# A change to a kernel

A Trainium2 kernel in raw Bass. Each change is traced through the code before it is run; then its result is given, and at the end why.

## The inputs

From the reference program:

~~~python
kernel_name = 'mk_adj_resnorm_d2_adj_r2_3f2e95'
~~~

The reference program's inputs, by name, type and shape:

~~~text
x: float32 [64, 128, 384]
adj: float32 [64, 128, 128]
L0_gnn_Wl: float32 [2, 384, 384]
L0_gnn_bl: float32 [2, 384]
L0_gnn_Ws: float32 [2, 384, 384]
L0_gnn_bs: float32 [2, 384]
L0_gnn_Wr: float32 [2, 384, 384]
L0_gnn_br: float32 [2, 384]
L0_gnn_ln_w: float32 [2, 384]
L0_gnn_ln_b: float32 [2, 384]
L1_gnn_wq: float32 [384, 384]
L1_gnn_bq: float32 [384]
L1_gnn_wk: float32 [384, 384]
L1_gnn_bk: float32 [384]
L1_gnn_wv: float32 [384, 384]
L1_gnn_bv: float32 [384]
L1_gnn_wo: float32 [384, 384]
L1_gnn_bo: float32 [384]
L1_gnn_w1: float32 [384, 1536]
L1_gnn_b1: float32 [1536]
L1_gnn_w2: float32 [1536, 384]
L1_gnn_b2: float32 [384]
L1_gnn_alpha1: float32 [384]
L1_gnn_gamma1: float32 [384]
L1_gnn_alpha2: float32 [384]
L1_gnn_gamma2: float32 [384]
~~~

## The kernel

This version passes the check below. Parts that the changes do not touch are left out, as marked.

~~~python
from contextlib import ExitStack
import concourse.bass as bass
from concourse import mybir
ALU = mybir.AluOpType
ACT = mybir.ActivationFunctionType
# ... lines 6 to 12 stand in the diff
    LN_EPS_OUT = 1e-5
    ATTN_EPS = 1e-10
    TEMPER_INV = float(D) ** -0.5
    RING = 4
    L, R, SELF = 0, 1, 2
    GAIN, SHIFT = 3, 4
    with ExitStack() as ctx:
        def sb(name, shape, dt=F32):
            return ctx.enter_context(nc.sbuf_tensor(name, shape, dt))
        def sem(name):
            return ctx.enter_context(nc.semaphore(name))
        masks = sb("a_masks", [128, 2, 128])
        w_raw = [sb(f"a_w_raw{m}", [128, KC * D]) for m in range(3)]
# ... lines 26 to 32 stand in the diff
        hT_lo = [sb(f"a_hT_lo{l}", [128, KC, 128], F32R) for l in range(N_LAYER)]
        neg_max = sb("a_neg_max", [128, 1])
        exp_bias = sb("a_exp_bias", [128, 1])
        expo = sb("a_expo", [128, S])
        z_sum = sb("a_z_sum", [128, 1])
        e_adj = sb("a_e_adj", [128, S])
# ... lines 39 to 41 left out
        attn = sb("a_attn", [128, 2, S])
        diag_scr = sb("a_diag_scr", [128, S])
# ... lines 44 to 61 left out
        mv2 = sb("a_mv2", [128, 2])
        var_eps2 = sb("a_var_eps2", [128, 1])
# ... lines 64 to 70 stand in the diff
        p_aT = bank("a_p_aT")
        p_T = bank("a_p_T")
        p_hl, p_hs, p_hr = bank("a_p_hl"), bank("a_p_hs"), bank("a_p_hr")
        p_ctx = [bank("a_p_ctx0"), bank("a_p_ctx1")]
        s_const = sem("s_const")
# ... lines 76 to 82 stand in the diff
        s_t_hi = sem("s_t_hi")
        s_t_lo = sem("s_t_lo")
# ... lines 85 to 114 left out
        s_y = sem("s_y")
# ... lines 116 to 119 left out
        s_centred2 = sem("s_centred2")
        s_rstd2 = sem("s_rstd2")
# ... lines 122 to 128 stand in the diff
            return i * (2 * RING) + (2 * off - 1 + layer)
        def wait(eng, s, value):
            if not isinstance(value, int) or value > 0:
                eng.wait_ge(s, value)
        def steps(eng, half):
# ... lines 134 to 137 left out
            with eng.Fori(0, n_batch // RING - 2) as i:
# ... lines 139 to 147 left out
        def three_passes(eng, out, a, b, start, stop):
            a_hi, a_lo = a
            b_hi, b_lo = b
            eng.matmul(out, a_hi, b_hi, start=start, stop=False)
            eng.matmul(out, a_hi, b_lo, start=False, stop=False)
            return eng.matmul(out, a_lo, b_hi, start=False, stop=stop)
        def flat(ap):
            return ap.rearrange("p a b -> p (a b)")
# ... lines 156 to 160 left out
        def piece(j):
            m, k = divmod(j, KC)
            hi, lo = (part[:, k, :] for part in w_split[m])
            raw = w_raw[m % 3][:, k * D:(k + 1) * D]
            if m < 2:
                DH = D // H
# ... lines 167 to 172 stand in the diff
            eng.tensor_tensor(lo, raw, hi.bitcast(F32), ALU.subtract).then_inc(s_alo[j % 2], 1)
        with nc.Block() as block:
            @block.sync
            def _(sp):
                sp.dma_start(x_in[0][:, :], x[0]).then_inc(s_in[0], 16)
                sp.dma_start(w_raw[L][:, :], w_gcn[0, L]).then_inc(s_wload[L], 16)
                sp.dma_start(adj_in[0][:, :], adj[0]).then_inc(s_in[0], 16)
                sp.dma_start(w_raw[R][:, :], w_gcn[0, R]).then_inc(s_wload[R], 16)
                sp.dma_start(rows[0][:, :, :], rows_gcn[0]).then_inc(s_rows[0], 16)
                sp.dma_start(w_raw[SELF][:, :], w_gcn[0, SELF]).then_inc(s_wload[SELF], 16)
                for t in range(1, RING):
# ... lines 184 to 194 stand in the diff
                    sp.dma_start(x1[t], x1_out[slot % 2][:, :]).then_inc(s_free[slot % 2], 16)
                with sp.Fori(0, n_batch // RING - 1) as i:
                    for slot in range(RING):
                        done = i * RING + slot
                        sp.wait_ge(s_y, done + 1)
                        sp.dma_start(x_in[slot][:, :], x[done + RING]).then_inc(s_in[slot], 16)
                        sp.dma_start(adj_in[slot][:, :], adj[done + RING]).then_inc(s_in[slot], 16)
                        store(done, i, slot)
                sp.wait_ge(s_alo[0], 2)
                sp.wait_ge(s_alo[1], 1)
# ... lines 205 to 212 stand in the diff
                pool.wait_ge(s_const, 1)
                pool.affine_select(out=masks[:, 0, :], in_=masks[:, 0, :], compare_op=ALU.is_gt, fill=0.0,
# ... lines 215 to 217 left out
                for s in range(2):
                    pool.memset(x1_out[s][:, :], 0.0).then_inc(s_free[s], 16)
                for parts in w_split[0:2]:
                    for part in parts:
                        pool.memset(part[:, :, :].bitcast(F32), 0.0).then_inc(s_const, 1)
                def norm_scale(q):
                    wait(pool, s_normed, q - 1)
                    pool.wait_ge(s_var, q)
                    pool.tensor_tensor(rstd[:, :], var_eps[:, :], exponent[:, :], ALU.pow).then_inc(s_rstd, 1)
# ... lines 227 to 229 left out
                def norm_shift(q, src, i, off):
                    if src == 0:
                        pool.wait_ge(s_t, q + 1)
                    else:
                        wait(pool, s_y, i * RING + (off - 2))
# ... lines 235 to 237 left out
                def residual_scale(n):
                    wait(pool, s_x1, n - 1)
                    pool.wait_ge(s_var2, n)
                    pool.tensor_tensor(rstd2[:, :], var_eps2[:, :], exponent[:, :], ALU.pow).then_inc(s_rstd2, 1)
                def transposed_lo(n, layer_to):
                    pool.wait_ge(s_t_hi, n + 1)
                    wait(pool, s_p_hs, buffers_free(n))
                    pool.tensor_tensor(flat(hT_lo[layer_to][:, :, :]), flat(hT[layer_to][:, :, :]),
                                       flat(hT_hi[layer_to][:, :, :].bitcast(F32)), ALU.subtract).then_inc(s_t_lo, 1)
                def half(i, off, layer):
                    q = half_no(i, off, layer)
                    static = isinstance(i, int)
                    t = RING * i + off if static else None
                    first = static and t == 0
                    last = static and t == n_batch
                    src = 0 if static and q == 1 else 1 if last else 1 - layer
                    no_next = static and layer == 1 and t == n_batch - 1
                    if last:
                        transposed_lo(q, 1)
                    if last or (layer == 0 and not (static and t < 3)):
                        residual_scale(i * RING + (off - 2))
                    if not first:
# ... lines 260 to 262 left out
                    pool.tensor_tensor(hl_lo[:, :], hl[:, :], hl_hi[:, :].bitcast(F32), ALU.subtract).then_inc(s_hl_lo, 1)
                    late = static and q == 1
                    if first:
                        transposed_lo(1, 0)
                    elif not (last or no_next or late):
                        transposed_lo(q + 1, 1 - layer)
# ... lines 269 to 278 stand in the diff
                    for j in pieces_of(i, off, layer):
                        if j % 2 == 0:
                            low_piece(pool, j)
                    if late:
                        transposed_lo(2, 1)
                transposed_lo(0, 0)
# ... lines 285 to 293 stand in the diff
            def _(act):
                def transposed(n, layer_to, relu):
                    act.wait_ge(s_t, n + 1)
                    wait(act, s_p_hs, buffers_free(n))
                    act.activation(flat(hT[layer_to][:, :, :]), p_T[:, 0:D],
# ... lines 299 to 306 stand in the diff
                    q = half_no(i, off, layer)
                    static = isinstance(i, int)
                    t = RING * i + off if static else None
                    first = static and t == 0
                    last = static and t == n_batch
                    no_next = static and layer == 1 and t == n_batch - 1
                    if last:
                        transposed(q, 1, True)
                    late = static and q == 1
                    act.wait_ge(s_bias_exp, q + 1)
                    wait(act, s_attn, q)
# ... lines 318 to 323 stand in the diff
                    act.wait_ge(s_hl, q + 1)
                    wait(act, s_ctx, q)
                    act.activation(hl_hi[:, :], hl[:, :], ACT.Copy).then_inc(s_hl_hi, 1)
                    act.wait_ge(s_aT, q + 1)
                    act.activation(flat(aT_hi[:, :, :]), p_aT[:, 0:2 * S], ACT.Copy).then_inc(s_aT_hi, 1)
# ... lines 329 to 335 stand in the diff
                        transposed(2, 1, True)
                    if last or (layer == 0 and not (static and t < 3)):
                        write_x1(i, off - 3)
                    for j in pieces_of(i, off, layer):
                        act.wait_ge(s_wload[j // KC % 3], 16 * (N_LAYER + 1 + j // (3 * KC)))
# ... lines 341 to 343 left out
                def norm_apply(q):
                    act.wait_ge(s_mean, q)
                    wait(act, s_scaled, q - 1)
                    act.activation(normed[:, :], ctx_s[:, :], ACT.Identity, bias=neg_mean[:, 0:1]).then_inc(s_centred, 1)
                    act.wait_ge(s_rstd, q)
                    act.wait_ge(s_centred, q)
                    act.activation(normed[:, :], normed[:, :], ACT.Copy, scale=rstd[:, 0:1]).then_inc(s_normed, 1)
                def write_x1(i, off):
# ... lines 352 to 354 left out
                    act.wait_ge(s_free[slot], i * (16 * RING // 2) + 16 * (off // 2 + 1))
                    act.activation(x1_out[slot][:, :], y_res[:, :], ACT.Identity, bias=neg_mean2[:, 0:1]).then_inc(s_centred2, 1)
                    act.wait_ge(s_rstd2, n)
# ... lines 358 to 367 stand in the diff
                def scores_max(q):
                    dve.wait_ge(s_u, q + 1)
                    wait(dve, s_exp, q)
                    dve.tensor_reduce(neg_max[:, :], p_u[:, 0:S], AX.X, ALU.max, negate=True).then_inc(s_max, 1)
# ... lines 372 to 390 left out
                def residual(n, slot):
                    wait(dve, s_centred2, n - 1)
                    dve.wait_ge(s_o, n)
                    dve.scalar_tensor_tensor(out=y_res[:, :], in0=o_nat[:, :], scalar=0.0, in1=x_in[slot][:, :],
                                             op0=ALU.max, op1=ALU.add).then_inc(s_y, 1)
                def residual_stats(n):
                    dve.wait_ge(s_y, n)
# ... lines 398 to 410 left out
                def half(i, off, layer):
                    q = half_no(i, off, layer)
                    static = isinstance(i, int)
                    t = RING * i + off if static else None
                    first = static and t == 0
                    last = static and t == n_batch
                    no_next = static and layer == 1 and t == n_batch - 1
                    slot = (off - layer) % RING
                    if first:
                        dve.wait_ge(s_rows[0], 16)
                    elif static and q == 2:
                        dve.wait_ge(s_rows[1], 16)
                    outer = last or (layer == 0 and not (static and t < 3))
                    if first:
# ... lines 425 to 430 left out
                    dve.scalar_tensor_tensor(out=e_adj[:, :], in0=expo[:, :], scalar=1.0, in1=adj_in[slot][:, :],
# ... lines 432 to 434 left out
                    if not first:
                        context_sum(q, 0 if last else layer)
# ... lines 437 to 441 left out
                    if not first:
# ... lines 443 to 445 left out
                    if not first:
# ... lines 447 to 449 left out
                    dve.scalar_tensor_tensor(out=attn[:, :, :], in0=e_adj[:, :].unsqueeze(1).broadcast_to([128, 2, S]),
                                             scalar=r_den[:, 0:1], in1=masks[:, :, :],
                                             op0=ALU.mult, op1=ALU.mult).then_inc(s_attn, 1)
                    with_bias(q, layer, L, p_hl, s_p_hl, hl, s_hl_lo, s_hl)
                    if not first:
                        norm_mean(q)
                    wait(dve, s_diag, q)
                    dve.scalar_tensor_tensor(out=diag_scr[:, :], in0=e_adj[:, :], scalar=r_den[:, 0:1], in1=ident[:, :],
                                             op0=ALU.mult, op1=ALU.mult, accum_out=diag[:, 0:1]).then_inc(s_diag, 1)
# ... lines 459 to 464 stand in the diff
                    dve.wait_ge(s_hr_hi, q + 1)
                    wait(dve, s_ctx, q)
                    dve.tensor_tensor(hr_lo[:, :], hr[:, :], hr_hi[:, :].bitcast(F32), ALU.subtract).then_inc(s_hr_lo, 1)
                    if layer == 1 and not last and not (static and t < 2):
                        residual(i * RING + (off - 1), (off - 2) % RING)
                    with_bias(q, layer, SELF, p_hs, s_p_hs, hs, s_ctx_s, s_hs)
# ... lines 471 to 482 stand in the diff
                    dve.wait_ge(s_stats2, n)
# ... lines 484 to 496 stand in the diff
            def _(pe):
                def transposes(n, src):
                    wait(pe, s_t_full, n)
                    for k in range(KC):
                        mm = pe.transpose(p_T[:, k * 128:(k + 1) * 128], src[:, k * 128:(k + 1) * 128], ident[:, :])
                    mm.then_inc(s_t, 1)
                def scores(q, layer):
                    pe.wait_ge(s_t_full, q + 1)
                    wait(pe, s_exp, q)
                    for k in range(KC):
                        mm = pe.matmul(p_u[:, 0:S], hT[layer][:, k, :], hT[layer][:, k, :], start=(k == 0), stop=(k == KC - 1))
                    mm.then_inc(s_u, 1)
                pe.wait_ge(s_in[0], 32)
                transposes(0, x_in[0])
                scores(0, 0)
                def half(i, off, layer):
                    q = half_no(i, off, layer)
                    static = isinstance(i, int)
                    t = RING * i + off if static else None
                    first = static and t == 0
                    last = static and t == n_batch
                    no_next = static and layer == 1 and t == n_batch - 1
# ... lines 519 to 525 stand in the diff
                        return mm
                    if last:
# ... lines 528 to 530 left out
                    def next_transposes():
                        if first:
                            pe.wait_ge(s_in[1], 32)
                            transposes(1, x_in[1])
                        elif last or no_next:
# ... lines 536 to 539 left out
                        else:
                            nxt = off + 1
                            pe.wait_ge(s_in[nxt % RING], i * 32 + 32 * (nxt // RING + 1))
                            transposes(q + 1, x_in[nxt % RING])
                    pe.wait_ge(s_t_lo, q + 1)
                    wait(pe, s_hl, q)
                    project(p_hl, L).then_inc(s_p_hl, 1)
                    late = static and q == 1
# ... lines 548 to 550 left out
                    project(p_hr, R).then_inc(s_p_hr, 1)
                    pe.wait_ge(s_attn, q + 1)
                    wait(pe, s_aT_lo, q)
                    for a in range(2):
                        mm = pe.transpose(p_aT[:, a * 128:(a + 1) * 128], attn[:, a, :], ident[:, :])
                    mm.then_inc(s_aT, 1)
                    wait(pe, s_hs, q)
                    project(p_hs, SELF).then_inc(s_p_hs, 1)
                    if late:
                        next_transposes()
                    if first:
                        scores(1, 0)
                    elif not (last or no_next):
# ... lines 564 to 568 left out
                    three_passes(pe, p_ctx[par][:, 0:D], (aT_hi[:, 0, :], aT_lo[:, 0, :]), (hl_hi[:, :], hl_lo[:, :]),
                                 True, False)
# ... lines 571 to 577 stand in the diff
    NCH = H * HP // 128
    GB = 4
    NT = GB * S
    RMS_EPS = 1e-6
    SCALE = float(DH) ** -0.5
    XR = 4
    PERIOD = 2 * GB
    with ExitStack() as ctx:
        def sb(name, shape, dt=F32):
            return ctx.enter_context(nc.sbuf_tensor(name, shape, dt))
        def sem(name):
            return ctx.enter_context(nc.semaphore(name))
        (wq_hi, wq_lo), (wk_hi, wk_lo), (wv_hi, wv_lo), (wo_hi, wo_lo) = w_split
        w1_hi, w1_lo = w1_split
# ... lines 592 to 598 stand in the diff
        xT_hi = [sb(f"b_xT_hi{p}", [128, KC, NT], F32R) for p in range(2)]
        xT_lo = [sb(f"b_xT_lo{p}", [128, KC, NT], F32R) for p in range(2)]
        q_sb, k_sb = ([sb(f"b_{a}{p}", [128, NT]) for p in range(2)] for a in "qk")
        v_sb = [sb(f"b_v{p}", [128, GB, D]) for p in range(2)]
        prob = [sb(f"b_prob{p}", [128, 2, GB, S]) for p in range(2)]
# ... lines 604 to 606 left out
        pT_sb = sb("b_pT_sb", [128, 2 * GB, S])
# ... lines 608 to 617 left out
        p_q = ctx.enter_context(nc.psum_tensor("b_p_q", [128, NT], F32))
        p_k = ctx.enter_context(nc.psum_tensor("b_p_k", [128, NT], F32))
        p_s = ctx.enter_context(nc.psum_tensor("b_p_s", [128, 2, GB, S], F32))
        p_pT = ctx.enter_context(nc.psum_tensor("b_p_pT", [128, 2 * GB, S], F32))
        p_c = ctx.enter_context(nc.psum_tensor("b_p_c", [128, 512], F32))
        p_m = ctx.enter_context(nc.psum_tensor("b_p_m", [128, 512], F32))
        s_const = sem("b_s_const")
# ... lines 625 to 631 stand in the diff
        s_q, s_q_sb = sem("b_s_q"), sem("b_s_q_sb")
        s_k, s_k_sb = sem("b_s_k"), sem("b_s_k_sb")
# ... lines 634 to 645 left out
        s_y, s_sq, s_ms, s_rms = sem("b_s_y"), sem("b_s_sq"), sem("b_s_ms"), sem("b_s_rms")
        s_z, s_x2 = sem("b_s_z"), sem("b_s_x2")
        s_store = [sem(f"b_s_store{s}") for s in range(2)]
        class Item:
            def __init__(self, i, off):
                self.i, self.off = i, off
                self.static = isinstance(i, int)
                self.no = i * PERIOD + off
                self.exists = not self.static or 0 <= self.no < n_batch
# ... lines 655 to 657 left out
            def plus(self, d):
                return Item(self.i, self.off + d)
            def over(self, m):
                return self.i * (PERIOD // m) + self.off // m
        def wait(eng, s, value):
            if not isinstance(value, int) or value > 0:
                eng.wait_ge(s, value)
        def flat(ap):
            return ap.rearrange("p a b -> p (a b)")
        def t_bank(j):
            if j.static and j.no < 5:
                return (p_c, flat(p_pT[:, 0:GB, :]), flat(p_pT[:, GB:2 * GB, :]), flat(p_s[:, 0, :, :]), p_c)[j.no]
            return p_m
        LEAD, TAIL = 5, 7
        def steps(eng, step):
            for n in range(-LEAD, PERIOD):
                step(Item(0, n))
            with eng.Fori(1, n_batch // PERIOD - 1) as i:
# ... lines 676 to 679 left out
        def three_passes(eng, out, a, b, start, stop):
            a_hi, a_lo = a
            b_hi, b_lo = b
            eng.matmul(out, a_hi, b_hi, start=start, stop=False)
            eng.matmul(out, a_hi, b_lo, start=False, stop=False)
            return eng.matmul(out, a_lo, b_hi, start=False, stop=stop)
        COLS = w1.shape[2] // NT
        N_PIECE = KC * COLS
        def w1_piece(j):
            k, c = divmod(j, COLS)
            c = slice(c * NT, (c + 1) * NT)
            return w1[k][:, c], w1_hi[:, k, c], w1_lo[:, k, c]
        def piece_at(n):
            j = n.no - (n_batch - PERIOD) if n.static else -1
            return j if 0 <= j < N_PIECE else None
# ... lines 695 to 716 stand in the diff
                    if j.exists:
                        wait(sp, s_xbo, j.no - 1)
                        sp.dma_start(x_res[j.odd][:, :], x1[j.no]).then_inc(s_xr[j.odd], 16)
                    j = n.plus(-7)
# ... lines 721 to 730 stand in the diff
                for s in range(2):
                    sp.wait_ge(s_store[s], 16 * (n_batch // 2))
            @block.gpsimd
            def _(pool):
                pool.memset(b_qk[:, :, :], 0.0).then_inc(s_const, 1)
                pool.wait_ge(s_small, 16 * 5)
                def step(n):
                    j = n.plus(-5)
                    if j.exists:
                        pool.wait_ge(s_xr[j.odd], j.over(2) * 16 + 16)
                        wait(pool, s_y, j.no - 1)
                        pool.tensor_tensor(x_bo[j.odd][:, :], x_res[j.odd][:, :], rows[:, 0, :],
                                           ALU.add).then_inc(s_xbo, 1)
                    j = n.plus(-6)
                    if j.exists:
                        pool.wait_ge(s_ms, j.no + 1)
                        pool.tensor_tensor(r_rms[:, :], mean_sq[:, :], exponent[:, :], ALU.pow).then_inc(s_rms, 1)
                        pool.wait_ge(s_z, j.no + 1)
                        wait(pool, s_store[j.odd], j.over(2) * 16)
                        pool.tensor_tensor(x2_out[j.odd][:, :], z[:, :], rows[:, 2, :], ALU.add).then_inc(s_x2, 1)
# ... lines 751 to 757 stand in the diff
                        wait(act, s_rsum, n.no - 1)
                    for b in range(GB):
# ... lines 760 to 763 left out
                def step(n):
                    j = n.plus(5)
                    if j.exists:
                        act.wait_ge(s_t, j.no + 1)
                        act.activation(xT_hi[j.par][:, :, j.sub * S:(j.sub + 1) * S],
                                       t_bank(j)[:, 0:D].rearrange("p (k n) -> p k n", k=KC), ACT.Copy).then_inc(s_t_hi, 1)
                    j = n.plus(-1)
                    if j.exists:
                        act.wait_ge(s_pT, j.no + 1)
                        act.activation(flat(pT_sb[:, :, :]), flat(p_pT[:, :, :]), ACT.Copy).then_inc(s_pT_sb, 1)
                    if n.exists:
                        exps(n, 0)
                    j = n.plus(-5)
                    if j.exists:
                        act.wait_ge(s_cT, j.no + 1)
# ... lines 779 to 784 stand in the diff
                    if n.exists:
                        exps(n, 1).then_inc(s_exp, 1)
                    j = n.plus(1)
                    if j.exists:
# ... lines 789 to 791 left out
                    j = n.plus(-5)
                    if j.exists:
                        act.wait_ge(s_y, j.no + 1)
# ... lines 795 to 797 left out
                    j = piece_at(n)
                    if j is not None:
                        act.wait_ge(s_wload[j % 2], 16 * (j // 2 + 1))
                        act.activation(w1_piece(j)[1], w1_raw[j % 2][:, :], ACT.Copy).then_inc(s_whi, 1)
# ... lines 802 to 811 stand in the diff
                        dve.wait_ge(s_adj[n.par], n.over(PERIOD) * (16 * GB) + 16 * GB)
                        wait(dve, s_pT, n.no - 1)
                        for h in range(2):
                            dve.wait_ge(s_sc, n.no * 2 + (h + 1))
                            dve.scalar_tensor_tensor(out=flat(prob[n.odd][:, h, :, :]), in0=flat(p_s[:, h, :, :]), scalar=SCALE,
                                                     in1=flat(adj_in[n.par][:, :, :]), op0=ALU.mult, op1=ALU.add)\
# ... lines 818 to 821 left out
                    j = n.plus(5)
                    if j.exists:
                        dve.wait_ge(s_t_hi, j.no + 1)
                        c = slice(j.sub * S, (j.sub + 1) * S)
                        dve.tensor_tensor(xT_lo[j.par][:, :, c], t_bank(j)[:, 0:D].rearrange("p (k n) -> p k n", k=KC),
                                          xT_hi[j.par][:, :, c].bitcast(F32), ALU.subtract).then_inc(s_t_lo, 1)
                    j = n.plus(-1)
                    if j.exists:
                        dve.wait_ge(s_exp, j.no + 1)
                        dve.reciprocal(flat(r_sum[j.odd][:, :, :]), flat(row_sum[j.odd][:, :, :])).then_inc(s_rsum, 1)
                    j = n.plus(-2)
                    if j.exists:
# ... lines 834 to 841 left out
                    j = n.plus(-5)
                    if j.exists:
                        dve.wait_ge(s_cT_hi, j.no + 1)
                        dve.tensor_tensor(cT_lo[:, :], p_m[:, 0:D], cT_hi[:, :].bitcast(F32), ALU.subtract).then_inc(s_cT_lo, 1)
                    j = n.plus(-6)
                    if j.exists:
# ... lines 848 to 854 left out
                    j = n.plus(-5)
                    if j.exists:
                        dve.wait_ge(s_xbo, j.no + 1)
                        dve.wait_ge(s_o, j.no + 1)
                        dve.tensor_tensor(y[j.odd][:, :], p_m[:, 0:D], x_bo[j.odd][:, :], ALU.add).then_inc(s_y, 1)
                    j = piece_at(n.plus(-1))
                    if j is not None:
                        dve.wait_ge(s_whi, j + 1)
                        _, hi, lo = w1_piece(j)
                        dve.tensor_tensor(lo, w1_raw[j % 2][:, :], hi.bitcast(F32), ALU.subtract).then_inc(s_wlo, 1)
                steps(dve, step)
            @block.tensor
            def _(pe):
# ... lines 868 to 873 left out
                def step(n):
                    if n.exists:
# ... lines 876 to 878 left out
                        for h in range(2):
                            r = slice(h * HP, h * HP + DH)
                            for b in range(GB):
                                c = slice(b * S, (b + 1) * S)
# ... lines 883 to 886 left out
                    j = n.plus(5)
                    if j.exists:
                        if j.static and j.no < 5:
                            wait(pe, s_t_lo, 1 if j.no == 4 else 0)
                        else:
                            pe.wait_ge(s_v_sb, n.plus(2).no + 1)
                        pe.wait_ge(s_x[j.off % XR], j.over(XR) * 16 + 16)
                        for k in range(KC):
                            mm = pe.transpose(t_bank(j)[:, k * 128:(k + 1) * 128], x_in[j.off % XR][:, k * 128:(k + 1) * 128],
                                              ident[:, :])
                        mm.then_inc(s_t, 1)
                    j = n.plus(-1)
                    if j.exists:
                        pe.wait_ge(s_exp, j.no + 1)
                        wait(pe, s_pT_sb, j.no)
                        for h in range(2):
                            for b in range(GB):
                                mm = pe.transpose(p_pT[:, h * GB + b, :], prob[j.odd][:, h, b, :], ident[:, :])
# ... lines 905 to 911 left out
                    if j.exists:
                        pe.wait_ge(s_cn, j.no - j.sub + GB)
                        if n.plus(5).exists:
                            pe.wait_ge(s_t_lo, n.plus(5).no + 1)
                        elif n.plus(2).exists:
                            pe.wait_ge(s_v_sb, n.plus(2).no + 1)
                        wait(pe, s_y, j.no)
# ... lines 919 to 948 left out
                    if j.exists:
                        pe.wait_ge(s_t_lo, j.no + 1)
                        if n.plus(-5).exists:
                            pe.wait_ge(s_y, n.plus(-5).no + 1)
                        elif n.plus(5).static and n.plus(5).no < 5:
                            wait(pe, s_v_sb, j.no)
                        elif n.plus(5).exists:
                            pe.wait_ge(s_t_lo, n.plus(5).no + 1)
# ... lines 957 to 962 left out
def phase_feed_forward(nc, ident, exponent, x1, x2, w1_split, b1, w2, rows_ff, out, n_batch, S, D, F):
    KC = D // 128
    FC = F // 128
    GB = 4
# ... lines 967 to 971 left out
    with ExitStack() as ctx:
        def sb(name, shape, dt=F32):
            return ctx.enter_context(nc.sbuf_tensor(name, shape, dt))
        def sem(name):
            return ctx.enter_context(nc.semaphore(name))
        w1_hi, w1_lo = w1_split
        w_raw = [sb(f"c_w_raw{k}", [128, D * FC // KC]) for k in range(KC)]
# ... lines 979 to 1001 left out
        def bank(name):
            return ctx.enter_context(nc.psum_tensor(name, [128, 512], F32))
# ... lines 1004 to 1006 left out
        s_small = sem("c_s_small")
        s_wload = [sem(f"c_s_wload{k}") for k in range(KC)]
        s_whi = sem("c_s_whi")
        s_wlo = sem("c_s_wlo")
# ... lines 1011 to 1024 left out
        s_y = sem("c_s_y")
# ... lines 1026 to 1036 left out
        def wait(eng, s, value):
            if not isinstance(value, int) or value > 0:
                eng.wait_ge(s, value)
# ... lines 1040 to 1063 left out
        with nc.Block() as block:
            @block.sync
            def _(sp):
                sp.dma_start(x2_in[0][:, :, :], x2_v[0]).then_inc(s_x2[0], 16)
                sp.dma_start(b1_col[:, :], b1).then_inc(s_small, 16)
                sp.dma_start(rows[:, :, :], rows_ff).then_inc(s_small, 16)
                for k in range(KC):
                    sp.dma_start(w_raw[k][:, :], w2[k]).then_inc(s_wload[k], 16)
                sp.dma_start(x1_in[0][:, :, :], x1_v[0]).then_inc(s_x1[0], 16)
                def group(i, p):
                    if not is_last(i, p):
                        wait(sp, s_y, batches(i, p, 0))
# ... lines 1076 to 1092 left out
            def _(pool):
                for k in range(1, KC):
                    hi, lo = W_PARTS[k]
                    pool.wait_ge(s_whi, k + 1)
                    pool.tensor_tensor(lo, w_raw[k][:, :], hi.bitcast(F32), ALU.subtract).then_inc(s_wlo_pool, 1)
                pool.wait_ge(s_small, 32)
# ... lines 1099 to 1128 left out
            def _(act):
# ... lines 1130 to 1136 left out
                act.wait_ge(s_small, 32)
                def weights_hi(k):
                    act.wait_ge(s_wload[k], 16)
                    act.activation(W_PARTS[k][0], w_raw[k][:, :], ACT.Copy).then_inc(s_whi, 1)
# ... lines 1141 to 1145 left out
                def squares(i, p):
                    for b in range(GB):
                        n = batches(i, p, b)
                        act.wait_ge(s_y, n + 1)
# ... lines 1150 to 1167 left out
            def _(dve):
                def transposed_lo(i, p, b, first=False):
                    dve.wait_ge(s_t_hi, batches(i, p, b) + 1)
                    dve.tensor_tensor(xT_lo[p % 2][:, :, b * S:(b + 1) * S],
                                      t_bank(b, first)[:, 0:D].rearrange("p (k n) -> p k n", k=KC),
                                      xT_hi[p % 2][:, :, b * S:(b + 1) * S].bitcast(F32), ALU.subtract).then_inc(s_t_lo, 1)
# ... lines 1174 to 1176 left out
                dve.wait_ge(s_whi, 1)
                dve.tensor_tensor(lo, w_raw[0][:, :], hi.bitcast(F32), ALU.subtract).then_inc(s_wlo, 1)
                dve.wait_ge(s_small, 32)
                def hidden(n, par):
# ... lines 1181 to 1184 left out
                    dve.tensor_tensor(hid_lo[par][:, :], hid[:, :], hid_hi[par][:, :].bitcast(F32),
                                      ALU.subtract).then_inc(s_hid_lo, 1)
                def sums(i, p):
                    for b in range(GB):
# ... lines 1189 to 1194 left out
                        dve.tensor_tensor(y[b][:, :], p_f2[b][:, 0:D], x2_in[p][:, b, :], ALU.add).then_inc(s_y, 1)
# ... lines 1196 to 1211 left out
                def normalise(n, b, stores):
                    dve.wait_ge(s_rstd, n + 1)
                    wait(dve, s_store[b], stores)
                    dve.tensor_scalar(o_out[b][:, :], z[b][:, :], mv[b][:, 0:1], rstd[b][:, 0:1],
                                      ALU.subtract, ALU.mult).then_inc(s_o, 1)
# ... lines 1217 to 1237 left out
            def _(pe):
                def transposes(i, p, b, first=False):
                    pe.wait_ge(s_x2[p % 2], i * 16 + 16 * (p // 2 + 1))
                    if not first:
                        wait(pe, s_t_lo, batches(i, p, b))
                    for k in range(KC):
                        mm = pe.transpose(t_bank(b, first)[:, k * 128:(k + 1) * 128],
                                          x2_in[p % 2][:, b, k * 128:(k + 1) * 128], ident[:, :])
# ... lines 1246 to 1254 left out
                def out_product(i, p, f):
# ... lines 1256 to 1258 left out
                    if is_first(i, p) and f % (FC // KC) == 0:
                        part = f // (FC // KC)
                        pe.wait_ge(s_wlo if part == 0 else s_wlo_pool, max(part, 1))
                    for b in range(GB):
                        if f == 0:
                            wait(pe, s_y, batches(i, p, b) - (GB - 1))
                        c = slice(b * S, (b + 1) * S)
# ... lines 1266 to 1288 left out
def make_constants(nc, ident, exponent):
    with nc.semaphore("k_s_const") as s_const, nc.Block() as block:
        @block.gpsimd
        def _(pool):
            pool.memset(ident[:, :], 0.0).then_inc(s_const, 1)
            pool.memset(exponent[:, :], -0.5)
            pool.wait_ge(s_const, 1)
            pool.affine_select(out=ident[:, :], in_=ident[:, :], compare_op=ALU.not_equal, fill=1.0,
                               base=0, pattern=[[-1, 128]], channel_multiplier=1)
def graph_stack_kernel(nc, x, adj, w_gcn, rows_gcn, w_attn, bqk, rows_at, w1, b1, w2, rows_ff, out):
    n_batch, S, D = x.shape
    F = b1.shape[0] * b1.shape[1]
    H = 2 * bqk.shape[3]
    KC = D // 128
    HP = 64
    x1 = nc.dram_tensor("x1_scratch", (n_batch, S, D), F32, kind="Internal").ap()
    x2 = nc.dram_tensor("x2_scratch", (n_batch, S, D), F32, kind="Internal").ap()
    with ExitStack() as ctx:
        def parts(name, cols, to):
            return [to.enter_context(nc.sbuf_tensor(f"{name}_{part}", [128, KC, cols], F32R)) for part in ("hi", "lo")]
        ident = ctx.enter_context(nc.sbuf_tensor("k_ident", [128, 128], F32))
# ... lines 1310 to 1319 stand in the diff
    import numpy as _np
    P, D, F, H, L = 128, 384, 1536, 8, 2
    KC, FC = D // P, F // P
# ... lines 1323 to 1327 left out
    w_gcn = w.transpose(0, 1, 3, 2).reshape(L, 3, KC, P, D).transpose(0, 1, 3, 2, 4).reshape(L, 3, P, KC * D)
    rows_gcn = _np.stack([a['L0_gnn_bl'], a['L0_gnn_br'], a['L0_gnn_bs'], a['L0_gnn_ln_w'], a['L0_gnn_ln_b']], 1)
    return {
        'x': a['x'],
        'adj': a['adj'],
        'w_gcn': w_gcn,
        'rows_gcn': _np.broadcast_to(rows_gcn[:, None], (L, P, 5, D)),
        'w_attn': _np.stack([a[f'L1_gnn_w{m}'] for m in 'qkvo']).reshape(4, KC, P, D).transpose(0, 2, 1, 3).reshape(4, P, KC * D),
        'bqk': _np.stack([a['L1_gnn_bq'], a['L1_gnn_bk']]).reshape(2, H // 2, 2, D // H).transpose(0, 2, 3, 1),
        'rows_at': every_partition(a['L1_gnn_bo'], a['L1_gnn_alpha1'], a['L1_gnn_gamma1'], a['L1_gnn_bv']),
        'w1': a['L1_gnn_w1'].reshape(KC, P, F),
# ... lines 1339 to 1360 left out
~~~

## The check

Each version is built for the chip and then run in the instruction-level simulator with its race detector on. The run must end, and the outputs must be finite and agree with the reference within bounds. A version can fail by a data race, a semaphore race, a deadlock, NaN or inf, wrong values, a read of memory that it has not written, or a refusal by the build. The simulator fills memory that was never written with NaN and refuses most reads of bytes that still belong to an earlier tile.

## Change 1, to the kernel above

~~~diff
--- before.py
+++ after.py
@@ -6,7 +6,7 @@
 AX = mybir.AxisListType
 F32 = mybir.dt.float32
 F32R = mybir.dt.float32r
-def phase_graph_conv(nc, ident, exponent, x, adj, w_gcn, rows_gcn, x1, w_attn, w_split, n_batch, S, D, H):
+def phase_graph_conv(nc, ident, exponent, x_ring, x1_out, s_free, s_x1_in, x, adj, w_gcn, rows_gcn, x1, w_attn, w_split, n_batch, S, D, H):
     KC = D // 128
     N_LAYER = 2
     LN_EPS_GCN = 1e-12
@@ -26,7 +26,7 @@
         w_hi = [[sb(f"a_w_hi{l}{m}", [128, KC, D], F32R) for m in range(3)] for l in range(N_LAYER)]
         w_lo = [[sb(f"a_w_lo{l}{m}", [128, KC, D], F32R) for m in range(3)] for l in range(N_LAYER)]
         rows = [sb(f"a_rows{l}", [128, 5, D]) for l in range(N_LAYER)]
-        x_in = [sb(f"a_x_in{s}", [128, D]) for s in range(RING)]
+        x_in = x_ring
         adj_in = [sb(f"a_adj_in{s}", [128, S]) for s in range(RING)]
         hT = [sb(f"a_hT{l}", [128, KC, 128]) for l in range(N_LAYER)]
         hT_hi = [sb(f"a_hT_hi{l}", [128, KC, 128], F32R) for l in range(N_LAYER)]
@@ -64,7 +64,6 @@
         neg_mean2 = sb("a_neg_mean2", [128, 1])
         rstd2 = sb("a_rstd2", [128, 1])
         filler = sb("a_filler", [128, 1])
-        x1_out = [sb(f"a_x1_out{s}", [128, D]) for s in range(2)]
         def bank(name):
             return ctx.enter_context(nc.psum_tensor(name, [128, 512], F32))
         p_u = bank("a_p_u")
@@ -76,7 +75,7 @@
         s_wload = [sem(f"s_wload{m}") for m in range(3)]
         s_rows = [sem(f"s_rows{l}") for l in range(N_LAYER)]
         s_whi = sem("s_whi")
-        s_wlo = [sem(f"s_wlo{l}") for l in range(N_LAYER)]
+        s_wlo = [[sem(f"s_wlo{l}{m}") for m in range(3)] for l in range(N_LAYER)]
         s_in = [sem(f"s_in{s}") for s in range(RING)]
         s_t = sem("s_t")
         s_t_full = sem("s_t_full")
@@ -122,7 +121,6 @@
         s_x1 = sem("s_x1")
         s_ahi = sem("s_ahi")
         s_alo = [sem(f"s_alo{e}") for e in range(2)]
-        s_free = [sem(f"s_x1_free{s}") for s in range(2)]
         def half_no(i, off, layer):
             if isinstance(i, int) and RING * i + off in (0, n_batch):
                 return 0 if i == 0 else 2 * n_batch - 1
@@ -167,6 +165,10 @@
                 hi, lo = (part.rearrange("p (h d) -> p h d", h=H)[:, :, 0:DH] for part in (hi, lo))
                 raw = raw.rearrange("p (h d) -> p h d", h=H)
             return raw, hi, lo
+        def weights_lo(eng, l, m):
+            eng.wait_ge(s_whi, 3 * l + m + 1)
+            eng.tensor_tensor(flat(w_lo[l][m][:, :, :]), w_raw[m][:, :],
+                              flat(w_hi[l][m][:, :, :].bitcast(F32)), ALU.subtract).then_inc(s_wlo[l][m], 1)
         def low_piece(eng, j):
             eng.wait_ge(s_ahi, j + 1)
             raw, hi, lo = piece(j)
@@ -184,11 +186,11 @@
                     sp.dma_start(x_in[t][:, :], x[t]).then_inc(s_in[t], 16)
                     sp.dma_start(adj_in[t][:, :], adj[t]).then_inc(s_in[t], 16)
                 for m in (L, R, SELF):
-                    sp.wait_ge(s_wlo[0], m + 1)
+                    sp.wait_ge(s_wlo[0][m], 1)
                     sp.dma_start(w_raw[m][:, :], w_gcn[1, m]).then_inc(s_wload[m], 16)
                 sp.dma_start(rows[1][:, :, :], rows_gcn[1]).then_inc(s_rows[1], 16)
                 for m in range(3):
-                    sp.wait_ge(s_wlo[1], m + 1)
+                    sp.wait_ge(s_wlo[1][m], 1)
                     sp.dma_start(w_raw[m][:, :], w_attn[m]).then_inc(s_wload[m], 16)
                 def store(t, i, slot):
                     sp.wait_ge(s_x1, t + 1)
@@ -205,8 +207,8 @@
                 sp.dma_start(w_raw[0][:, :], w_attn[3]).then_inc(s_wload[0], 16)
                 for t in range(n_batch - RING, n_batch):
                     store(t, 0, t % RING)
-                for s in range(2):
-                    sp.wait_ge(s_free[s], 16 * (n_batch // 2 + 1))
+                    sp.wait_ge(s_y, t + 1)
+                    sp.dma_start(x_in[t % RING][:, :], x1[t % RING]).then_inc(s_x1_in[t % RING], 16)
             @block.gpsimd
             def _(pool):
                 pool.memset(masks[:, :, :], 1.0).then_inc(s_const, 1)
@@ -269,10 +271,7 @@
                     if not first:
                         norm_gain(q, src)
                     if first:
-                        for m in (L, R, SELF):
-                            pool.wait_ge(s_whi, 3 + m + 1)
-                            pool.tensor_tensor(flat(w_lo[1][m][:, :, :]), w_raw[m][:, :],
-                                               flat(w_hi[1][m][:, :, :].bitcast(F32)), ALU.subtract).then_inc(s_wlo[1], 1)
+                        weights_lo(pool, 1, SELF)
                         pool.wait_ge(s_rows[1], 16)
                     else:
                         norm_shift(q, src, i, off)
@@ -285,9 +284,9 @@
                 pool.wait_ge(s_rows[0], 16)
                 steps(pool, half)
                 n = 2 * n_batch
-                residual_scale(n_batch - 1)
                 norm_scale(n)
                 norm_gain(n, 1)
+                residual_scale(n_batch - 1)
                 norm_shift(n, 1, n_batch // RING, n_batch % RING + 1)
                 residual_scale(n_batch)
             @block.scalar
@@ -299,8 +298,8 @@
                                    ACT.Relu if relu else ACT.Copy).then_inc(s_t_full, 1)
                     act.wait_ge(s_t_full, n + 1)
                     act.activation(flat(hT_hi[layer_to][:, :, :]), flat(hT[layer_to][:, :, :]), ACT.Copy).then_inc(s_t_hi, 1)
-                def weights_hi(l):
-                    for m in (L, R, SELF):
+                def weights_hi(l, which):
+                    for m in which:
                         act.wait_ge(s_wload[m], 16 * (l + 1))
                         act.activation(flat(w_hi[l][m][:, :, :]), w_raw[m][:, :], ACT.Copy).then_inc(s_whi, 1)
                 def half(i, off, layer):
@@ -318,6 +317,7 @@
                     act.activation(expo[:, :], p_u[:, 0:S], ACT.Exp, bias=exp_bias[:, 0:1],
                                    scale=TEMPER_INV, accum_out=z_sum[:, 0:1]).then_inc(s_exp, 1)
                     if first:
+                        weights_hi(1, (L, R))
                         transposed(1, 0, False)
                     elif not (last or no_next or late):
                         transposed(q + 1, 1 - layer, layer == 0)
@@ -329,7 +329,7 @@
                     act.wait_ge(s_hr, q + 1)
                     act.activation(hr_hi[:, :], hr[:, :], ACT.Copy).then_inc(s_hr_hi, 1)
                     if first:
-                        weights_hi(1)
+                        weights_hi(1, (SELF,))
                     else:
                         norm_apply(q)
                     if late:
@@ -358,10 +358,10 @@
                     act.wait_ge(s_centred2, n)
                     act.activation(x1_out[slot][:, :], x1_out[slot][:, :], ACT.Copy, scale=rstd2[:, 0:1]).then_inc(s_x1, 1)
                 transposed(0, 0, False)
-                weights_hi(0)
+                weights_hi(0, (L, R, SELF))
                 steps(act, half)
+                norm_apply(2 * n_batch)
                 write_x1(n_batch // RING, n_batch % RING - 2)
-                norm_apply(2 * n_batch)
                 write_x1(n_batch // RING, n_batch % RING - 1)
             @block.vector
             def _(dve):
@@ -459,6 +459,9 @@
                     if not first:
                         norm_var(q)
                     with_bias(q, layer, R, p_hr, s_p_hr, hr, s_hr_lo, s_hr)
+                    if first:
+                        weights_lo(dve, 1, L)
+                        weights_lo(dve, 1, R)
                     dve.wait_ge(s_aT_hi, q + 1)
                     dve.tensor_tensor(flat(aT_lo[:, :, :]), p_aT[:, 0:2 * S], flat(aT_hi[:, :, :].bitcast(F32)),
                                       ALU.subtract).then_inc(s_aT_lo, 1)
@@ -471,12 +474,8 @@
                     for j in pieces_of(i, off, layer):
                         if j % 2 == 1:
                             low_piece(dve, j)
-                    if last:
-                        residual(n_batch - 1, (n_batch - 2) % RING)
                 for m in (L, R, SELF):
-                    dve.wait_ge(s_whi, m + 1)
-                    dve.tensor_tensor(flat(w_lo[0][m][:, :, :]), w_raw[m][:, :],
-                                      flat(w_hi[0][m][:, :, :].bitcast(F32)), ALU.subtract).then_inc(s_wlo[0], 1)
+                    weights_lo(dve, 0, m)
                 steps(dve, half)
                 def outer_statistics(n):
                     residual_stats(n)
@@ -484,13 +483,14 @@
                     dve.memset(filler[:, :], 0.0)
                     residual_mean(n)
                     residual_var(n)
-                outer_statistics(n_batch - 1)
                 context_sum(2 * n_batch, 1)
                 norm_stats(2 * n_batch)
                 dve.wait_ge(s_stats, 2 * n_batch)
                 dve.memset(filler[:, :], 1.0)
                 norm_mean(2 * n_batch)
                 norm_var(2 * n_batch)
+                residual(n_batch - 1, (n_batch - 2) % RING)
+                outer_statistics(n_batch - 1)
                 residual(n_batch, (n_batch - 1) % RING)
                 outer_statistics(n_batch)
             @block.tensor
@@ -519,7 +519,7 @@
                     par = 0 if first else 1 if last else 1 - layer
                     def project(out, m):
                         if static and q in (0, 2):
-                            pe.wait_ge(s_wlo[layer], m + 1)
+                            pe.wait_ge(s_wlo[layer][m], 1)
                         for k in range(KC):
                             mm = three_passes(pe, out[:, 0:D], (hT_hi[layer][:, k, :], hT_lo[layer][:, k, :]),
                                               (w_hi[layer][m][:, k, :], w_lo[layer][m][:, k, :]), k == 0, k == KC - 1)
@@ -571,7 +571,7 @@
                     three_passes(pe, p_ctx[par][:, 0:D], (aT_hi[:, 1, :], aT_lo[:, 1, :]), (hr_hi[:, :], hr_lo[:, :]),
                                  False, True).then_inc(s_ctx, 1)
                 steps(pe, half)
-def phase_attention(nc, ident, exponent, x1, adj, w_split, bqk, rows_at, x2, w1, w1_split, n_batch, S, D, H):
+def phase_attention(nc, ident, exponent, x_ring, s_x1_in, x1_stores, x1, adj, w_split, bqk, rows_at, x2, w1, w1_split, n_batch, S, D, H):
     KC = D // 128
     DH = D // H
     HP = 64
@@ -592,7 +592,7 @@
         b_qk = sb("b_b_qk", [128, 2, NCH])
         rows = sb("b_rows", [128, 4, D])
         w1_raw = [sb(f"b_w1_raw{s}", [128, NT]) for s in range(2)]
-        x_in = [sb(f"b_x_in{s}", [128, D]) for s in range(XR)]
+        x_in = x_ring
         x_res = [sb(f"b_x_res{s}", [128, D]) for s in range(2)]
         x_bo = [sb(f"b_x_bo{s}", [128, D]) for s in range(2)]
         adj_in = [sb(f"b_adj_in{p}", [128, GB, S]) for p in range(2)]
@@ -625,7 +625,7 @@
         s_small = sem("b_s_small")
         s_wload = [sem(f"b_s_wload{s}") for s in range(2)]
         s_whi, s_wlo = sem("b_s_whi"), sem("b_s_wlo")
-        s_x = [sem(f"b_s_xin{s}") for s in range(XR)]
+        s_x = s_x1_in
         s_xr = [sem(f"b_s_xr{s}") for s in range(2)]
         s_adj = [sem(f"b_s_adj{p}") for p in range(2)]
         s_t, s_t_hi, s_t_lo = sem("b_s_t"), sem("b_s_t_hi"), sem("b_s_t_lo")
@@ -695,22 +695,22 @@
         with nc.Block() as block:
             @block.sync
             def _(sp):
-                for s in range(2):
-                    sp.dma_start(x_in[s][:, :], x1[s]).then_inc(s_x[s], 16)
+                for b in range(GB):
+                    sp.dma_start(adj_in[0][:, b, :], adj[b]).then_inc(s_adj[0], 16)
                 sp.wait_ge(s_const, 1)
                 for a in range(2):
                     for h in range(2):
                         sp.dma_start(b_qk[h * HP:h * HP + DH, a, :], bqk[a, h]).then_inc(s_small, 16)
                 sp.dma_start(rows[:, :, :], rows_at).then_inc(s_small, 16)
-                for j in range(2):
-                    sp.dma_start(w1_raw[j][:, :], w1_piece(j)[0]).then_inc(s_wload[j], 16)
+                for s, value in x1_stores:
+                    sp.wait_ge(s, value)
                 def step(n):
                     j = n.plus(7)
-                    if j.exists and not (j.static and j.off < 2):
+                    if j.exists and not (j.static and j.no < XR):
                         wait(sp, s_t, j.no - XR + 1)
                         sp.dma_start(x_in[j.off % XR][:, :], x1[j.no]).then_inc(s_x[j.off % XR], 16)
                     j = n.plus(5)
-                    if j.exists:
+                    if j.exists and not (j.static and j.no < GB):
                         wait(sp, s_logit, j.no * 2 - 2 * (GB + j.sub))
                         sp.dma_start(adj_in[j.par][:, j.sub, :], adj[j.no]).then_inc(s_adj[j.par], 16)
                     j = n.plus(-4)
@@ -721,10 +721,11 @@
                     if j.exists:
                         sp.wait_ge(s_x2, j.no + 1)
                         sp.dma_start(x2[j.no], x2_out[j.odd][:, :]).then_inc(s_store[j.odd], 16)
-                    j = piece_at(n.plus(1))
-                    if j is not None and j >= 2:
-                        sp.wait_ge(s_wlo, j - 1)
-                        sp.dma_start(w1_raw[j % 2][:, :], w1_piece(j)[0]).then_inc(s_wload[j % 2], 16)
+                    pieces = (0, 1) if piece_at(n) == 0 else (piece_at(n.plus(1)),)
+                    for j in pieces:
+                        if j is not None:
+                            wait(sp, s_wlo, j - 1)
+                            sp.dma_start(w1_raw[j % 2][:, :], w1_piece(j)[0]).then_inc(s_wload[j % 2], 16)
                 for m in range(-7, -LEAD):
                     step(Item(0, m))
                 steps(sp, step)
@@ -751,7 +752,6 @@
                 steps(pool, step)
             @block.scalar
             def _(act):
-                act.wait_ge(s_small, 16 * 5)
                 def exps(n, h):
                     act.wait_ge(s_max, n.no * 2 + (h + 1))
                     if h == 0:
@@ -779,6 +779,8 @@
                         act.activation(cT_hi[:, :], p_m[:, 0:D], ACT.Copy).then_inc(s_cT_hi, 1)
                     j = n.plus(1)
                     if j.exists:
+                        if j.static and j.no == 0:
+                            act.wait_ge(s_small, 16 * 5)
                         act.wait_ge(s_q, j.no + 1)
                         act.activation(q_sb[j.odd][:, :], p_q[:, :], ACT.Identity,
                                        bias=b_qk[:, 0, j.sub:j.sub + 1]).then_inc(s_q_sb, 1)
@@ -802,10 +804,11 @@
                 steps(act, step)
             @block.vector
             def _(dve):
-                dve.wait_ge(s_small, 16 * 5)
                 def step(n):
                     j = n.plus(2)
                     if j.exists:
+                        if j.static and j.no == 0:
+                            dve.wait_ge(s_small, 16 * 5)
                         dve.wait_ge(s_v, j.no + 1)
                         dve.tensor_tensor(v_sb[j.par][:, j.sub, :], p_m[:, 0:D], rows[:, 3, :], ALU.add).then_inc(s_v_sb, 1)
                     if n.exists:
@@ -1310,10 +1313,17 @@
         exponent = ctx.enter_context(nc.sbuf_tensor("k_exponent", [128, 1], F32))
         w1_split = parts("k_w1", F, ctx)
         make_constants(nc, ident, exponent)
+        RING = 4
         with ExitStack() as attn:
             w_split = [parts(f"k_w{m}", cols, attn) for m, cols in (("q", H * HP), ("k", H * HP), ("v", D), ("o", D))]
-            phase_graph_conv(nc, ident, exponent, x, adj, w_gcn, rows_gcn, x1, w_attn, w_split, n_batch, S, D, H)
-            phase_attention(nc, ident, exponent, x1, adj, w_split, bqk, rows_at, x2, w1, w1_split, n_batch, S, D, H)
+            x_ring = [attn.enter_context(nc.sbuf_tensor(f"k_x_ring{s}", [128, D], F32)) for s in range(RING)]
+            x1_out = [attn.enter_context(nc.sbuf_tensor(f"k_x1_out{s}", [128, D], F32)) for s in range(2)]
+            s_x1_in = [attn.enter_context(nc.semaphore(f"s_x1_in{s}")) for s in range(RING)]
+            s_free = [attn.enter_context(nc.semaphore(f"s_x1_free{s}")) for s in range(2)]
+            phase_graph_conv(nc, ident, exponent, x_ring, x1_out, s_free, s_x1_in, x, adj, w_gcn, rows_gcn, x1,
+                             w_attn, w_split, n_batch, S, D, H)
+            x1_stores = [(s, 16 * (n_batch // 2 + 1)) for s in s_free]
+            phase_attention(nc, ident, exponent, x_ring, s_x1_in, x1_stores, x1, adj, w_split, bqk, rows_at, x2, w1, w1_split, n_batch, S, D, H)
         phase_feed_forward(nc, ident, exponent, x1, x2, w1_split, b1, w2, rows_ff, out, n_batch, S, D, F)
 _OUTS = [((64, 128, 384), 'float32')]
 def _laid_out(t):
~~~

### Trace

1. The hunks in order.
- The `phase_graph_conv` signature gains `x_ring, x1_out, s_free, s_x1_in`. `x_in = x_ring`, and the local `x1_out` and `s_free` go.
- `s_wlo` becomes `[layer][m]`, and the helper `weights_lo` is added.
- SP waits on `s_wlo[0][m]` and `s_wlo[1][m]`. Its tail drops the `s_free` waits and loads `x1[0..3]` into the ring on `s_x1_in`.
- Pool's first half does only layer 1 SELF. Pool's tail puts `residual_scale(n_batch - 1)` after `norm_gain`.
- ACT splits `weights_hi(1)` into (L, R) and (SELF,). Its tail puts `norm_apply` first.
- DVE makes the low parts of layer 1 L and R. `residual(63)` and its statistics move behind `norm_var(128)`.
- PE waits on `s_wlo[layer][m]`.
- Attention takes the ring and its semaphores, preloads adjacency 0..3, waits on `x1_stores`, skips the loads already made, starts `w1` pieces at step 56, and moves the `s_small` waits of ACT and DVE.
- The top level allocates ring, `x1_out` and both semaphore lists in `attn`.

2. Weights of layer 1. ACT raises `s_whi` to 1, 2, 3 in its prologue, to 4, 5 after the first exp, and to 6 after `hr_hi`. `weights_lo` waits `3 * l + m + 1`: L 4, R 5, SELF 6, which matches. ACT's wait of 32 on `s_wload[L]` needs SP's second load, which needs `s_wlo[0][L]` from DVE's prologue. That needs only ACT's prologue, so there is no cycle. DVE reaches `weights_lo(dve, 1, L)` after `with_bias` R. ACT's step before `hl_hi` has already issued (L, R), so 4 and 5 arrive. Pool waits for 6, which follows `hr_hi`, which needs `s_hr`, raised before DVE's new block. This closes too.

3. Can `w_raw` be overwritten early? SP waits `s_wlo[1][m]` before the `w_attn[m]` load. That increment follows both the low subtraction and, through `s_whi`, the ACT read. PE at q = 2 is layer 1 and waits for each matrix by its own semaphore, whichever engine wrote it. One increment meets each wait. `flat` is defined above the helper. The operands are SBUF tensors of 128 partitions, legal on DVE.

4. Tail of the graph phase, with `n_batch` 64. Pool's last half issues `norm_shift(127)`, which gives `s_o` 63. DVE then runs context, statistics, mean and variance for 128, and `residual(63)`, needing `s_centred2` 62 and `s_o` 63. ACT's `write_x1(i, off - 3)` in the last half supplies the former. `outer_statistics(63)` gives `s_var2` 63.
Pool: `norm_scale(128)` needs `s_var` 128, now before the residual. `norm_gain(128)` needs ACT's `norm_apply(128)`, now ACT's first tail item. Then `residual_scale(63)`, and `norm_shift(128)` waits `s_y` 16 * 4 + 1 - 2 = 63. ACT's `write_x1` for 63 follows `norm_apply`. DVE's `residual(64)` waits `s_centred2` 63 and `s_o` 64. Every wait is met by something earlier, so no deadlock.

5. Does `norm_gain(128)` now run before `residual(63)` has read `o_nat`? It can. In a middle trip an odd q makes `s_o`, and in half q + 1 DVE issues `norm_var(q + 1)` above `residual(...)`. So the gain of q + 1 was already unordered with that residual. The writer guarded by `s_y` is `norm_shift`. The new tail has the order of a middle trip.

6. Same-engine reads: `context_sum(128)` now follows the last half directly, after `with_bias(... SELF, p_hs ..., hs ...)` and any low piece. The Trainium skill's VectorE page says the DRAIN after each DVE op does not make a read after write safe, even on one engine. Formerly `residual` and the self-waits such as `dve.wait_ge(s_y, n)` stood between. If `context_sum` reads `hs`, it needs its own wait on `s_hs` or an equivalent. Its body is left out, so this stays a residual risk and not a finding. The printed self-waits (`s_y`, `s_stats`, `s_stats2`) show explicit waits as the habit. `dve.wait_ge(s_stats, 2 * n_batch)` still precedes `norm_mean`.

7. SP's preload. For t = 60..63, SP waits `s_x1` t + 1, stores, waits `s_y` t + 1, and loads `x_in[t % 4]` from `x1[t % 4]`. The last reader of the slot is `residual(t + 1, t % 4)`, which increments `s_y`. PE's transposes of it lie upstream. Is `x1[0..3]` in DRAM by then? ACT's write of batch 60 waited on `s_free[0]` 512, batch 59 on `s_free[1]` 496. SP's `s_x1` wait of 61 inherits these, so stores up to 58 have landed. That covers rows 0..3, by semaphore and not by queue order.

8. The stores still in flight at the block's end use `x1_out` and `s_free`, which live in `attn`, so nothing reuses their bytes. `s_x1_in` and the ring live there as well. Attention's SP waits 16 * 33 = 528 on each `s_free`: 16 from the memset plus 32 stores. This stands before any `x_res` load and before the load of `x1[4]`.

9. Ring in attention. PE waits `j.over(4) * 16 + 16`: 16 for 0..3, met by the preloads. Item 4 is the first load not skipped, with `wait(sp, s_t, 1)`, and its target is 32. Item 8 waits `s_t` 5 and targets 48. Item 63 waits 60. Each slot has one load in flight. `off % 4` equals `no % 4` because PERIOD is 8.

10. Adjacency. Four preloads give `s_adj[0]` 64. Items 0..3 are skipped, and 4..7 go to parity 1 with waits at 0. Item 8 waits `s_logit` 8, after DVE's wait of 64. The count is kept, and no other DMA can fill the first 64.

11. `w1` pieces, `N_PIECE` 9. Could piece 0 load twice, at 55 and 56? Item 55 is in the `Fori` (i = 6, off 7), so `plus(1)` is not static and `piece_at` gives None. Step 56 loads 0 and 1 with skipped waits. Step 57 loads piece 2 after `s_wlo` 1, which DVE gives in its step 57. SP's other waits at step 56 are `s_t` 60, `s_logit` 112, `s_xbo` 51 and `s_x2` 50, all produced by steps up to 55. ACT's wait at its step 56 can be met.

12. `s_small` is 5 DMAs, 80. ACT waits before the first `b_qk` read at item 0, and DVE before `rows[:, 3, :]` at its item 0. Their other printed work before that, transposed high and low copies, touches neither.

13. Space: the graph phase total is unchanged. Attention gains only `x1_out`, 2 * 1536 = 3072 B. The printed tensors come to about 167 KB against some 208 KiB, and the left-out ones add about 25 KB. Semaphores grow by 8 in the graph phase.

14. Weighing: no printed line gives a fault. The riskiest new access is the ring preload across the phase boundary, closed by `sp.wait_ge(s_y, t + 1)` on one side and PE's `s_x` wait on the other. What is left is the unseen self-waits of `context_sum`. The forecast is a pass.

Verdict before the run: it passes the check (chance of passing: 83 in 100).

### Result

The version passed the check.

## Why change 1 passed

A near version deadlocked:

~~~text
DeadlockException: Deadlock detected!
simulate(): machine quiescent with 11 timeline(s) still parked — deadlock:
  Core 0: DVE waits for ACT, ACT waits for SP, SP waits for DVE.
  The program has branches, so an instruction said to be still to come may never run.
  Core 0: DVE is stuck at I-5834 (TensorTensor, kernel.py:829): b_s_t_hi (Sem184) is 62 and must be >= 63. ACT I-5067 (Activation, kernel.py:768) would add 1, but comes 1 instruction after I-5065, where ACT is stuck; 1 more instruction would add to it.
[cut]
~~~

From that version to this one:

~~~diff
--- before.py
+++ after.py
@@ -722,9 +722,9 @@
                         sp.wait_ge(s_x2, j.no + 1)
                         sp.dma_start(x2[j.no], x2_out[j.odd][:, :]).then_inc(s_store[j.odd], 16)
-                    j = piece_at(n.plus(1))
-                    if j is not None:
-                        if j >= 2:
-                            sp.wait_ge(s_wlo, j - 1)
-                        sp.dma_start(w1_raw[j % 2][:, :], w1_piece(j)[0]).then_inc(s_wload[j % 2], 16)
+                    pieces = (0, 1) if piece_at(n) == 0 else (piece_at(n.plus(1)),)
+                    for j in pieces:
+                        if j is not None:
+                            wait(sp, s_wlo, j - 1)
+                            sp.dma_start(w1_raw[j % 2][:, :], w1_piece(j)[0]).then_inc(s_wload[j % 2], 16)
                 for m in range(-7, -LEAD):
                     step(Item(0, m))
~~~

The easiest place to break is the start of the `w1` pieces. The change removes the up-front loads of pieces 0 and 1, so the step code must issue them. `piece_at` returns None for a non-static item. Step 55 is the last `Fori` step (i = 6, off 7), so `piece_at(n.plus(1))` can never be 0. The line `pieces = (0, 1) if piece_at(n) == 0 else (piece_at(n.plus(1)),)` makes static step 56 load both; `wait(sp, s_wlo, j - 1)` is skipped at -1 and 0.

The near version had only `piece_at(n.plus(1))`: step 56 loaded piece 1, and piece 0 was never loaded. At the end of its step 56 ACT would wait for 16 on `s_wload[0]`. Piece 2, also on that semaphore, sits behind SP's wait for `s_wlo` 1 in step 57. DVE gives that at the end of its step 57, but first needs `s_t_hi` for item 62, which ACT adds only in step 57. The message agrees: `b_s_t_hi` "is 62 and must be >= 63", with DVE waiting for ACT, ACT for SP and SP for DVE. The part of it shown does not give the semaphores of ACT and SP, so those two are likely. The rule, that a wait needs a reachable increment, comes from the code and the message.

On a chip. No chip run of this version is shown, and a pass in the simulator leaves that open.

The trace in hindsight. The forecast was right. Step 11 decided it: it found that `piece_at` gives None across the `Fori` boundary and that step 56 loads pieces 0 and 1, though it asked about a double load and not a missing one. Step 14 named the ring preload as riskiest.

Step 7 is false in "batch 60 waited on `s_free[0]` 512, batch 59 on `s_free[1]` 496". By `i * (16 * RING // 2) + 16 * (off // 2 + 1)` the values are 496 and 480; 512 belongs to batch 62. Its conclusion stands: 496 is the memset plus 30 stores, up to batch 58.

Steps 4, 5 and 6 rested partly on left-out bodies. The pass settles, for the simulator, the doubt about `context_sum` and the order around `norm_gain`.

To carry over. When up-front loads move into a step function whose look-ahead returns None for loop-register items, check at the boundary from `Fori` to static steps that the first piece is still loaded by some step.
